# A change to a kernel

A Trainium2 kernel in Tile. Each change is traced through the code before it is run; then its result is given, and at the end why.

## The inputs

From the reference program:

~~~python
kernel_name = 'mk_decoder_postln_d1_seqx_r4_c090d8'
~~~

The reference program's inputs, by name, type and shape:

~~~text
x: float32 [4, 512, 512]
ctx_2048: float32 [4, 64, 512]
L0_attn_Wq: float32 [512, 512]
L0_attn_Wk: float32 [512, 512]
L0_attn_Wv: float32 [512, 512]
L0_attn_Wo: float32 [512, 512]
L0_xattn_ln_w: float32 [512]
L0_xattn_ln_b: float32 [512]
L0_xattn_wq: float32 [2048, 512]
L0_xattn_wq_scale: float32 []
L0_xattn_q_in_scale: float32 [512]
L0_xattn_wqx: float32 [2048, 512]
L0_xattn_wqx_scale: float32 []
L0_xattn_qx_in_scale: float32 [512]
L0_xattn_wk: float32 [1024, 512]
L0_xattn_wk_scale: float32 []
L0_xattn_k_in_scale: float32 [512]
L0_xattn_wv: float32 [1024, 512]
L0_xattn_wv_scale: float32 []
L0_xattn_v_in_scale: float32 [512]
L0_xattn_w_kv_x: float32 [2048, 512]
L0_xattn_qln_w: float32 [128]
L0_xattn_qln_b: float32 [128]
L0_xattn_kln_w: float32 [128]
L0_xattn_kln_b: float32 [128]
L0_xattn_qxln_w: float32 [128]
L0_xattn_qxln_b: float32 [128]
L0_xattn_kxln_w: float32 [128]
L0_xattn_kxln_b: float32 [128]
L0_xattn_wproj: float32 [512, 4096]
L0_xattn_proj_w_scale: float32 []
L0_xattn_proj_in_scale: float32 []
L0_xattn_proj_smooth: float32 [4096]
L0_ffn_w_gate_up: float32 [4096, 512]
L0_ffn_w_down: float32 [512, 2048]
~~~

## The kernel

This version passes the check below. Parts that the changes do not touch are left out, as marked.

~~~python
import math
from contextlib import ExitStack
import concourse.bass as bass
import concourse.tile as tile
from concourse import mybir
from concourse._compat import with_exitstack
from concourse.masks import make_identity
F32 = mybir.dt.float32
BF16 = mybir.dt.bfloat16
I32 = mybir.dt.int32
U16 = mybir.dt.uint16
F32R = mybir.dt.float32r
AF = mybir.ActivationFunctionType
ALU = mybir.AluOpType
AX = mybir.AxisListType
PSUM = bass.MemoryType.PSUM
P = 128
B, S, C = 4, 512, 512
SC = 64
NT = B * S // P
TPB = S // P
KC = C // P
G, HPG, D = 8, 2, 128
NH = G * HPG
F = 2048
FC = F // P
EPS = 1e-5
RND = 1.5 * 2.0**23
LN_W, LN_B = 0, 4
IN_SCALE = 8
SMOOTH = 24
QLN_W, QLN_B, QXLN_W, QXLN_B, KLN_W, KLN_B, KXLN_W, KXLN_B = range(56, 64)
NPAR = 64
WQ_S, WQX_S, WK_S, WV_S, PW_S, PIN_S = range(6)
# ... lines 35 to 53 left out
):
    nc = tc.nc
    sm_scale = 1.0 / math.sqrt(D)
    GP = G // 2
    nc.scalar.preload_act_table_set("natural_log_exp_and_others")
    def pool_in(stack, name, bufs, **kw):
        return stack.enter_context(tc.tile_pool(name=name, bufs=bufs, **kw))
    L, R = dict(side="left", reuse_waits="tile"), dict(side="right", reuse_waits="tile")
# ... lines 62 to 65 left out
    ident = const.tile([P, P], F32, name="ident")
    make_identity(nc, ident)
    nhalf = const.tile([P, 8], F32, name="nhalf")
    nc.vector.memset(nhalf, -0.5)
    x1d = [keep.tile([P, C], F32, name=f"x1d{t}", tag=f"x1d{t}") for t in range(NT)]
    x2d = [keep.tile([P, C], F32, name=f"x2d{t}", tag=f"x2d{t}") for t in range(NT)]
    def load_x(b, src, queue=nc.gpsimd, pool=xres):
        xb = [pool.tile([P, C], F32, name="x", tag="x") for _ in range(TPB)]
        for i in range(TPB):
            queue.dma_start(xb[i], src(b * TPB + i))
        return xb
    def rstd_of(var, scale=1.0):
        n = var.shape[1]
        y = small.tile([P, n], F32, name="rstd", tag=f"rstd{n}")
        nc.gpsimd.tensor_scalar(y, var, scale, EPS, ALU.mult, ALU.add)
        nc.gpsimd.tensor_tensor(y, y, nhalf[:, :n], ALU.pow)
        return y
    def transpose4(dst, src, idn):
        for c in range(4):
            nc.tensor.transpose(dst[:, c, :], src[:, c * P : (c + 1) * P], idn)
    par_t = const.tile([P, NPAR], F32, name="par_t")
    scal_t = const.tile([P, 6], F32, name="scal_t")
    inv_t = const.tile([P, SMOOTH + 2 * NH - IN_SCALE], F32, name="inv_t")
    psc_t = const.tile([P, 1], F32, name="psc_t")
    lsc_t = const.tile([P, 16], F32, name="lsc_t")
    qp_t = const.tile([P, 4], F32, name="qp_t")
    mag_t = const.tile([P, 48], F32, name="mag_t")
    tsc_t = const.tile([P, 2], F32, name="tsc_t")
    tinv_t = const.tile([P, 2], F32, name="tinv_t")
    rest_t = const.tile([P, 4 * G], F32, name="rest_t")
    flag_t = const.tile([P, 1], I32, name="flag_t")
    nrnd = const.tile([P, 1], F32, name="nrnd")
    nc.vector.memset(nrnd, -RND)
    ones = const.tile([P, P], F32, name="ones")
    nc.vector.memset(ones, 1.0)
    ident_h = const.tile([P, P], BF16, name="ident_h")
    nc.vector.tensor_copy(ident_h, ident)
    fqp = hat = lnp = quants = ps_mm = ps_t = ps_s = None
    def open_inputs(stack, right):
        nonlocal fqp, lnp, quants
        fqp = pool_in(stack, "fqp", 1)
        lnp = pool_in(stack, "lnp", 4)
        quants = pool_in(right, "quants", 4, **R)
# ... lines 109 to 111 left out
    class Later:
        def __init__(self):
            self.todo, self.slot = [], 0
        def add(self, ready, due, cost, f):
            at = sum(1 for e in self.todo if e[0] <= self.slot + due)
            self.todo.insert(at, (self.slot + due, self.slot + ready, cost, f))
        def run(self, room):
            for e in list(self.todo):
                due, ready, cost, f = e
                if ready <= self.slot and (room > 0 or due <= self.slot):
                    self.todo.remove(e)
                    room -= cost
                    f()
    later = Later()
    early = []
    def run_early():
        while early:
            early.pop(0)()
    def ln_statistics(t, i, st6, mv):
        nc.vector.bn_stats(st6[:, i, :], t)
        nc.vector.bn_aggr(mv[:, i, :], st6[:, i, :])
    def ln_tiles():
        return [small.tile([P, TPB, k], F32, name=f"x_ln{k}", tag=f"x_ln{k}", bufs=3) for k in (6, 2)]
    def ln_apply(mv, src, dst, then, due=3):
        y = rstd_of(mv[:, :, 1])
        def apply(t):
            nc.vector.tensor_scalar(
                dst[t], src[t], mv[:, t, 0:1], y[:, t : t + 1], ALU.subtract, ALU.mult
            )
            then(t)
        for t in range(TPB):
            later.add(1, due, 0.6, lambda t=t: apply(t))
    def round_later(y, dst, due):
        n = y.shape[1]
        add, ms = later.add, []
        def exponent():
            ms.append(fqp.tile([P, n], BF16, name="fq_m", bufs=2))
            nc.vector.tensor_scalar(
                ms[0].bitcast(U16), y.bitcast(U16), 0x7F80, None, ALU.bitwise_and)
# ... lines 151 to 157 left out
    class Inputs:
        def __init__(self, b, xb=None, then=lambda t: None):
            xb = xb or load_x(b, lambda t: x1d[t], nc.sync)
            xbs[b] = xb
            self.qa = qas[b] = {}
            self.lns = [None] * KC
            self.xh = xh = [hat.tile([P, C], F32, name="xh", tag="hat") for _ in range(TPB)]
            ln = ln_tiles()
            for i in range(TPB):
                later.add(1, 2, 0.9, lambda i=i: ln_statistics(xb[i], i, *ln))
            later.add(1, 2, 0.0, lambda: ln_apply(ln[1], xb, xh, then))
        def turn(self, c):
            pt = ps_t.tile([P, 4, P], F32, name="pt", tag="pt")
            for i in range(TPB):
                nc.tensor.transpose(pt[:, i, :], self.xh[i][:, c * P : (c + 1) * P], ident)
            def copy():
                ln = self.lns[c] = lnp.tile([P, S], F32, name="lnT")
                nc.scalar.activation(
                    ln, pt.rearrange("p i s -> p (i s)"), AF.Identity,
                    scale=par_t[:, LN_W + c : LN_W + c + 1], bias=par_t[:, LN_B + c : LN_B + c + 1],
                )
            early.append(copy)
        def quantise(self, w, c0, due=1):
            def begin():
                if c0 == 0:
                    self.qa[w] = quants.tile([P, KC, S], F32R, name="qa", tag="qa")
                y = fqp.tile([P, 2 * S], BF16, name="fq_y", bufs=4)
                for j in range(2):
                    col = 4 * w + c0 + j
                    nc.scalar.activation(
                        y[:, j * S : (j + 1) * S], self.lns[c0 + j], AF.Copy,
                        scale=inv_t[:, col : col + 1],
                    )
                round_later(y, self.qa[w][:, c0 : c0 + 2, :].rearrange("p c s -> p (c s)"), due)
            early.append(begin)
    wl_d = {
        (gp, w, c): keep.tile([P, 2, C], F32, name="wl_d", tag=f"wl{gp}_{w}_{c}")
        for gp in range(GP) for w in range(3) for c in range(KC)
    }
    wb_d = [keep.tile([P, 8, C], BF16, name="wb_d", tag=f"wb{gp}") for gp in range(GP)]
    kx_d = {(pr, g): keep.tile([P, P], F32, name="kx_d", tag=f"kx{pr}_{g}") for pr in range(2) for g in range(G)}
    vx_d = {(pr, g): keep.tile([P, D], F32, name="vx_d", tag=f"vx{pr}_{g}") for pr in range(2) for g in range(G)}
# ... lines 200 to 208 left out
    w_q, w_k, w_vT, w_o = (wA.tile([P, KC, C], F32, name=n, tag=n) for n in ("wq1", "wk1", "wvT", "wo1"))
    nc.gpsimd.dma_start(par_t, par)
    nc.gpsimd.dma_start(scal_t, scal.broadcast_to([P, 6]))
    def derive_params():
        nc.vector.reciprocal(inv_t, par_t[:, IN_SCALE : SMOOTH + 2 * NH])
        nc.vector.tensor_tensor(
            psc_t, scal_t[:, PIN_S : PIN_S + 1], scal_t[:, PW_S : PW_S + 1], ALU.mult
        )
        for w in range(4):
            nc.vector.tensor_scalar(
                lsc_t[:, 4 * w : 4 * w + 4], par_t[:, IN_SCALE + 4 * w : IN_SCALE + 4 * w + 4],
                scal_t[:, w : w + 1], None, ALU.mult,
            )
        nc.vector.tensor_scalar(qp_t, par_t[:, QLN_W : QXLN_B + 1], sm_scale, None, ALU.mult)
    def act(name):
        return actA.tile([P, 4, C], F32, name=name, tag="act")
    def product(lhs, rhs, n=C):
        ps = psA.tile([P, C], F32, name="psA_", tag="psA")
        for c in range(4):
            nc.tensor.matmul(ps[:, :n], lhsT=lhs(c), rhs=rhs(c), start=(c == 0), stop=(c == 3))
        return ps[:, :n]
    class Feature:
        def __init__(self, b):
            self.b = b
            self.xb = load_x(b, lambda t: x[t * P : (t + 1) * P, :], nc.sync, xA if b == 2 else xres)
        def gram(self):
            self.g = act("gram")
            for r in range(KC):
                yield lambda: product(
                    lambda i: self.xb[i][:, r * P : (r + 1) * P], lambda i: self.xb[i][:, r * P :],
                    C - r * P,
                ), lambda ps: nc.scalar.copy(self.g[:, r, r * P :], ps)
        def gram_by_rows(self):
            self.g = act("gram")
            def products():
                ps = [psA.tile([P, C], F32, name="psA_", tag="psA") for _ in range(KC)]
                for i in range(TPB):
                    for r in range(KC):
                        nc.tensor.matmul(
                            ps[r][:, : C - r * P], lhsT=self.xb[i][:, r * P : (r + 1) * P],
                            rhs=self.xb[i][:, r * P :], start=(i == 0), stop=(i == TPB - 1),
                        )
                return ps
            def copies(ps):
                for r in range(KC):
                    nc.scalar.copy(self.g[:, r, r * P :], ps[r][:, : C - r * P])
            yield products, copies
        def mirror(self, r, at_once=False):
            pt = ps_t.tile([P, 4, P], F32, name="ptA", tag="pt")
            for c in range(r):
                nc.tensor.transpose(pt[:, c, :], self.g[:, c, r * P : (r + 1) * P], ident)
            def copy():
                nc.vector.tensor_copy(
                    self.g[:, r, : r * P], pt[:, :r, :].rearrange("p c s -> p (c s)")
                )
            if at_once:
                copy()
            else:
                early.append(copy)
        def turn(self, i):
            if i == 0:
                self.xT = act("xT")
            turn_rows(self.xb[i], self.xT, i)
        def chain(self, name, lhs, rhs):
            dst = act(name)
            setattr(self, name, dst)
            for f in range(KC)[:: -1 if name == "h" else 1]:
                yield lambda: product(
                    lambda e: lhs[:, e, f * P : (f + 1) * P], lambda e: rhs[:, e, :]
                ), lambda ps: nc.scalar.copy(dst[:, f, :], ps)
        def scores(self):
            self.a = act("a1")
            def softmax(e, ps):
                nm = small.tile([P, 1], F32, name="nm")
                rs = small.tile([P, 1], F32, name="rsum")
                a = self.a[:, e, :]
                nc.vector.tensor_reduce(nm, ps, AX.X, ALU.max)
                nc.vector.tensor_scalar(nm, nm, -0.25, None, ALU.mult)
                nc.scalar.activation(a, ps, AF.Exp, bias=nm, scale=0.25, accum_out=rs)
                def quotients():
                    nc.vector.reciprocal(rs, rs)
                    nc.gpsimd.tensor_scalar(a, a, rs, 1.0, ALU.mult, ALU.mult)
                early.append(quotients)
# ... lines 292 to 295 left out
        def output(self):
            ln, due = ln_tiles(), 2 if self.b + 1 < B else 26
            def add(i, ps):
                nc.vector.tensor_tensor(self.xb[i], ps, self.xb[i], ALU.add)
                later.add(0, due, 0.9, lambda: ln_statistics(self.xb[i], i, *ln))
                if i == TPB - 1:
                    later.add(0, due, 0.0, lambda: ln_apply(ln[1], self.xb, self.xb, store, due + 1))
            def store(i):
                nc.sync.dma_start(x1d[self.b * TPB + i], self.xb[i])
                if i == TPB - 1 and self.b == 0:
                    later.add(0, 1, 0.0, first_inputs)
            for i in range(TPB):
# ... lines 308 to 310 left out
    def turn_rows(src, dst, i):
        pt = ps_t.tile([P, 4, P], F32, name="ptA", tag="pt")
        transpose4(pt, src, ident)
        early.append(lambda: nc.vector.tensor_copy(dst[:, :, i * P : (i + 1) * P], pt))
    def first_inputs():
        done = []
        def then(t):
            done.append(t)
            if len(done) == TPB:
                steps.extend(lambda c=c: new.turn(c) for c in range(KC))
                for w in (2, 3, 0, 1):
                    for c in (0, 2):
                        steps.extend((lambda w=w, c=c: new.quantise(w, c), lambda: None))
        new = Inputs(0, fa[0].xb, then)
    def prepare_linear(gp, w, c):
        gs = slice(2 * gp, 2 * gp + 2)
        r = prep.tile([P, 4, D], F32, name="wr", bufs=WR)
        if w < 2:
            src = wqkv[gs, :, c, QX0 * w : QX0 * w + 256].rearrange("g p n -> p g n")
            nc.sync.dma_start(r.rearrange("p (g h) d -> p g (h d)", g=2), src)
        else:
            for j in range(2):
                src = wqkv[gs, :, c, K0 + j * D : K0 + (j + 1) * D]
                nc.sync.dma_start(r[:, 2 * j : 2 * j + 2, :], src.rearrange("g p n -> p g n"))
        m = 4 if w < 2 else 2
        def center():
            mean = small.tile([P, m], F32, name="w_mean", tag=f"w_mean{m}")
            nc.vector.tensor_reduce(mean, r[:, :m, :], AX.X, ALU.add)
            nc.vector.scalar_tensor_tensor(
                r[:, :m, :], mean.unsqueeze(2).broadcast_to([P, m, D]), -1.0 / D, r[:, :m, :],
                ALU.mult, ALU.add,
            )
            early.append(first)
        def parts():
            for j, n, k in ((0, 4, w),) if w < 2 else ((0, 2, 2), (2, 2, 3)):
                yield (
                    slice(j * D, (j + n) * D), r[:, j : j + n, :].rearrange("p h d -> p (h d)"),
                    lsc_t[:, 4 * k + c : 4 * k + c + 1],
                )
        def first():
            d = prep.tile([P, 2, C], F32R, name="wd", bufs=3)
            for cols, src, scale in parts():
                nc.scalar.activation(d[:, 0, cols], src, AF.Copy, scale=scale)
            later.add(0, 3, 0.7, lambda: second(d))
        def second(d):
            for cols, src, scale in parts():
                nc.vector.scalar_tensor_tensor(
                    d[:, 1, cols], src, scale, d[:, 0, cols].bitcast(F32), ALU.mult, ALU.subtract
                )
            nc.sync.dma_start(wl_d[gp, w, c], d.bitcast(F32))
            finished()
        later.add(LAG, LAG + 4, 1.3, center)
    def prepare_proj(g, j):
        r = prep.tile([P, C], F32, name="wr", bufs=WR)
        nc.sync.dma_start(r, wproj[g, :, j, :])
        def convert():
            d = prep.tile([P, C], BF16, name="wb")
            nc.scalar.copy(d, r)
            nc.sync.dma_start(wb_d[g // 2][:, 4 * (g % 2) + j, :], d)
            nc.gpsimd.tensor_tensor(r, r, d, ALU.subtract)
            later.add(1, 2, 0.0, rest)
        def rest():
            nc.scalar.activation(r, r, AF.Abs, accum_out=rest_t[:, 4 * g + j : 4 * g + j + 1])
            finished()
        later.add(LAG, LAG + 2, 0.0, convert)
    def ternary_mean(w, n, j, i, at):
        r = prep.tile([P, C], F32, name="wr", bufs=WR)
        nc.sync.dma_start(r, w[j, :, i * C : (i + 1) * C])
        def add_up():
            nc.scalar.activation(r, r, AF.Abs, accum_out=mag_t[:, at : at + 1])
            finished()
        later.add(LAG, LAG + 2, 0.0, add_up)
    LAG, WR = 4, 10
    under_way = [0]
    def finished():
        under_way[0] -= 1
    wkv = []
    def load_context(g):
        wkv.append(prep.tile([P, KC, 2 * D], F32, name="wkv"))
        nc.gpsimd.dma_start(wkv[-1], wkvx[g])
    def context(*gs):
        def products(g):
            w = wkv.pop(0)
            pss = [psA.tile([P, C], F32, name="psA_", tag="psA") for _ in range(2)]
            for pr, ps in enumerate(pss):
                for c in range(KC):
                    nc.tensor.matmul(
                        ps[:, : 2 * D], lhsT=ctT[pr][:, c, :], rhs=w[:, c, :],
                        start=(c == 0), stop=(c == KC - 1),
                    )
            if g + 2 < G:
                load_context(g + 2)
            return pss
        def copies(g, pss):
            for pr, ps in enumerate(pss):
                st6 = small.tile([P, 6], F32, name="kx_st")
                mv = small.tile([P, 2], F32, name="kx_mv")
                nc.vector.bn_stats(st6, ps[:, :D])
                nc.vector.bn_aggr(mv, st6)
                kv = prep.tile([P, 2, D], F32, name="kv", bufs=4)
                nc.vector.tensor_copy(kv[:, 1, :], ps[:, D : 2 * D])
                nc.sync.dma_start(vx_d[pr, g], kv[:, 1, :])
                later.add(1, 1, 0.4, lambda pr=pr, ps=ps, mv=mv, kv=kv, y=rstd_of(mv[:, 1:2]): normalise(
                    pr, g, ps, mv, kv, y))
        def normalise(pr, g, ps, mv, kv, y):
            nc.vector.tensor_scalar(kv[:, 0, :], ps[:, :D], mv[:, 0:1], y, ALU.subtract, ALU.mult)
            turned.append((pr, g, kv))
# ... lines 418 to 420 left out
    def turn_context():
        pt = ps_t.tile([P, 4, P], F32, name="ptA", tag="pt")
        todo = turned[:]
        turned.clear()
        for j, (pr, g, kv) in enumerate(todo):
            nc.tensor.transpose(pt[:, j, :], kv[:, 0, :], ident)
        def copy():
            kT = prep.tile([P, 4, P], F32, name="kxT", bufs=1)
            n = len(todo)
            nc.scalar.activation(
                kT[:, :n, :], pt[:, :n, :], AF.Identity,
                scale=par_t[:, KXLN_W : KXLN_W + 1], bias=par_t[:, KXLN_B : KXLN_B + 1],
            )
            for j, (pr, g, kv) in enumerate(todo):
                nc.sync.dma_start(kx_d[pr, g], kT[:, j, :])
        early.append(copy)
    linear_jobs = [
        lambda gp=gp, w=w, c=c: prepare_linear(gp, w, c)
        for gp in range(GP) for w in (2, 0, 1) for c in range(KC)
    ]
    proj_jobs = [lambda g=g, j=j: prepare_proj(g, j) for g in range(G) for j in range(4)]
    side_jobs = [(linear_jobs, proj_jobs)[k % 5 % 2].pop(0) for k in range(len(linear_jobs + proj_jobs))]
    sums = [lambda j=j, i=i: ternary_mean(wgu, 8, j, i, 4 * j + i) for j in range(8) for i in range(4)]
    sums += [lambda j=j, i=i: ternary_mean(wdn, 4, j, i, 32 + 4 * j + i) for j in range(4) for i in range(4)]
    steps = []
    def begin(jobs):
        if jobs:
            under_way[0] += 1
            jobs.pop(0)()
    def run(part, extra=(), own=0.0):
        extra = list(extra)
        for multiply, take in part:
            run_early()
            ps = multiply()
            later.run(3.0 - own - 0.6 * bool(extra))
            if later.slot > 3 and own < 1.0:
                begin(side_jobs)
                if later.slot % 2:
                    begin(sums)
            if extra:
                extra.pop(0)()
            elif steps and own < 0.85:
                steps.pop(0)()
            take(ps)
            later.slot += 1
    in_order = ctx.enter_context(ExitStack())
    in_order.enter_context(tc.manual_schedule(engines={mybir.EngineType.PE}))
# ... lines 468 to 478 left out
    for pr in range(2):
        t = prep.tile([P, KC, 2, SC], F32, name="cT", tag=f"cT{pr}", bufs=1)
# ... lines 481 to 492 left out
    for b in range(B):
        me, nxt = fa[b], fa[b + 1] if b + 1 < B else None
        if nxt:
            run(nxt.gram(), 3 * nothing + [turn_context])
        else:
            run(context(6, 7), (), 1.5)
        if b + 2 < B:
            fa.append(Feature(b + 2))
        run(me.chain("m", me.a, w_o), each(nxt.mirror, (1, 2, 3)) if nxt else ())
        run(me.chain("z", w_vT, me.m), each(me.turn, range(4)) if nxt else [turn_context])
        if nxt:
            run(nxt.chain("h", nxt.g, w_k))
        run(me.output(), (), 0.8)
        if nxt:
            run(nxt.scores(), () if b + 2 < B else each(nxt.turn, range(4)), 0.9)
            if b < 2:
                run(context(2 * b + 2, 2 * b + 3), (), 1.5)
    while under_way[0] or side_jobs or sums or early or steps:
        run_early()
        later.run(3.0)
        begin(side_jobs)
        begin(sums)
        if steps:
            steps.pop(0)()
        later.slot += 1
    in_slots.close()
    tots = []
    def totals():
        for of in (mag_t[:, :32], mag_t[:, 32:], rest_t):
            tots.append(small.tile([P, 1], F32, name="t_tot"))
            nc.vector.tensor_reduce(tots[-1], of, AX.X, ALU.add)
    def totals_of_all():
        pm = ps_mm.tile([P, C], F32, name="pm", tag="mm")
        for j, tot in enumerate(tots):
            nc.tensor.matmul(pm[:, j : j + 1], lhsT=ones, rhs=tot, start=True, stop=True)
        for j, count in enumerate((2 * F * C, F * C)):
            nc.vector.tensor_scalar(tsc_t[:, j : j + 1], pm[:, j : j + 1], 1.0 / count, EPS, ALU.mult, ALU.max)
        nc.vector.reciprocal(tinv_t, tsc_t)
        nc.vector.tensor_scalar(flag_t, pm[:, 2:3], 0.0, None, ALU.not_equal)
# ... lines 532 to 536 left out
    def open_attention(stack, right, wl, v, p, pt, cq, wp, raw):
# ... lines 538 to 545 left out
        wpp = pool_in(stack, "wpp", wp, **L)
        hat = pool_in(stack, "hat", 8 if raw else 4, **L)
        hatk = pool_in(stack, "hatk", 4, **L) if raw else hat
        if raw:
            raws = pool_in(stack, "raws", 1, **L)
# ... lines 551 to 558 left out
    def statistics():
        while fresh:
            unit, w, i, ps = fresh.pop(0)
            n = 2 if w == 2 else 4
            stt = small.tile([P, n, 3], F32, name="qk_st", tag=f"qk_st{n}")
            for j in range(n // 2):
                nc.vector.bn_stats(
                    stt[:, 2 * j : 2 * j + 2, :].rearrange("p a b -> p (a b)"),
                    ps[:, 2 * j * D : (2 * j + 2) * D].rearrange("p (h d) -> p d h", h=2),
                )
            unscaled.append((unit, w, n, ps, rstd_of(stt[:, :, 2], 1.0 / D)))
    def scale(but=0):
        while len(unscaled) > but:
            unit, w, n, ps, y = unscaled.pop(0)
            xn = (hat if n == 4 else hatk).tile([P, n, D], F32, name="xn", tag="hat")
            nc.vector.tensor_tensor(
                xn, ps[:, : n * D].rearrange("p (h d) -> p h d", h=n),
                y.unsqueeze(2).broadcast_to([P, n, D]), ALU.mult,
            )
            unit.xn[w].append(xn)
    def flush():
        statistics()
        scale()
        while early or later.todo:
            run_early()
            later.run(0)
            later.slot += 1
    def head_inv(col):
        at = SMOOTH - IN_SCALE + col
        return inv_t[:, at : at + 1]
    class Unit:
        def __init__(self, u):
            self.b, self.gp = divmod(u, GP)
            self.xn = {0: [], 1: [], 2: []}
            self.qT, self.qxT, self.kT = [], [], []
            self.cq = {}
            self.half = {}
            self.pT = None
            self.kx, self.vx = {}, {}
        def load_linear(self, w):
            ws = [wts.tile([P, 2, C], F32R, name="wl", tag="wl") for _ in range(KC)]
            for c in range(KC):
                nc.sync.dma_start(ws[c].bitcast(F32), wl_d[self.gp, w, c])
            return ws
        def linear(self, w, i):
            if i == 0:
# ... lines 605 to 609 left out
            ps = ps_mm.tile([P, C], F32, name="pl", tag="mm")
            for a, at, n in ((2, 0, 256), (3, 256, 256)) if w == 2 else ((w, 0, C),):
                for c in range(KC):
                    for k in range(2):
                        nc.tensor.matmul(
                            ps[:, at : at + n], lhsT=self.qa[a][:, c, ts],
                            rhs=self.ws[c][:, k, at : at + n],
                            start=(c == 0 and k == 0), stop=(c == KC - 1 and k == 1),
                        )
            fresh.append((self, w, i, ps))
            if w == 2:
                self.val.append(vals.tile([P, 2 * D], F32, name="val"))
                nc.scalar.copy(self.val[i], ps[:, 2 * D :])
        def turn(self, w, j):
            dst, (name, n) = (self.qT, self.qxT, self.kT)[w], turned_as[w]
            if w == 2:
                sc, bi = par_t[:, KLN_W : KLN_W + 1], par_t[:, KLN_B : KLN_B + 1]
            else:
                sc, bi = qp_t[:, 2 * w : 2 * w + 1], qp_t[:, 2 * w + 1 : 2 * w + 2]
            pt = ps_t.tile([P, 4, P], F32, name="pt", tag="pt")
            for i in range(TPB):
                nc.tensor.transpose(pt[:, i, :], self.xn[w][i][:, j, :], ident)
            def copy():
                t = qkp.tile([P, S], F32, name=name, tag=name, bufs=n)
                nc.scalar.activation(
                    t, pt.rearrange("p i s -> p (i s)"), AF.Identity, scale=sc, bias=bi
                )
                dst.append(t)
            early.append(copy)
        def score(self, h, i):
            self.ps = ps_s.tile([P, S], F32, name="ps", tag="pt")
            nc.tensor.matmul(
                self.ps, lhsT=self.qT[h][:, i * P : (i + 1) * P], rhs=self.kT[h // 2],
                start=True, stop=True,
            )
            self.nm = small.tile([P, 1], F32, name="nm")
            nc.vector.tensor_reduce(self.nm, self.ps, AX.X, ALU.max, negate=True)
        def exponents(self):
            self.p = prob.tile([P, S], F32, name="p", tag="p")
            self.rs = small.tile([P, 1], F32, name="rsum")
            nc.scalar.activation(self.p, self.ps, AF.Exp, bias=self.nm, accum_out=self.rs)
        def quotients(self):
            nc.vector.reciprocal(self.rs, self.rs)
            nc.gpsimd.tensor_scalar(self.p, self.p, self.rs, 1.0, ALU.mult, ALU.mult)
        def part(self):
            p2 = planes.tile([P, 2, S], U16, name="p2", bufs=1)
            nc.gpsimd.tensor_copy(p2, self.p.bitcast(U16).rearrange("p (k h) -> p h k", h=2))
            return p2
        def send(self, p2):
            t2 = planes.tile([P, 2 * TPB, P], U16, name="t2", bufs=2)
            nc.sync.dma_start(t2, p2.rearrange("p h k -> p (h k)"), transpose=True)
            return t2
        def receive(self, i, t2):
            self.open_turned()
            nc.scalar.copy(
                self.pT[:, :, i * P : (i + 1) * P].bitcast(U16).rearrange("p c (q h) -> p c q h", h=2),
                t2.rearrange("p (h c) q -> p c q h", h=2),
            )
        def open_turned(self):
            if self.pT is None:
                self.pT = probT.tile([P, TPB, S], F32, name="pT")
        def turn_score(self, i, p):
            self.open_turned()
            pt = ps_t.tile([P, 4, P], F32, name="pt", tag="pt")
            transpose4(pt, p, ident)
            nc.scalar.copy(self.pT[:, :, i * P : (i + 1) * P], pt)
        def value(self, h):
            po = ps_mm.tile([P, S], F32, name="po", tag="mm")
            j = h // 2
            for c in range(TPB):
                nc.tensor.matmul(
                    po, lhsT=self.val[c][:, j * D : (j + 1) * D], rhs=self.pT[:, c, :],
                    start=(c == 0), stop=(c == TPB - 1),
                )
            self.pT = None
            early.append(lambda: self.finish(0, j, h % 2, po))
        def finish(self, half, j, h, po):
            if h == 0:
                self.half[half] = fqp.tile([P, 2 * S], BF16, name="fq_y", bufs=4)
            y = self.half[half]
            inv = head_inv(half * NH + (2 * self.gp + j) * HPG + h)
            nc.scalar.activation(y[:, h * S : (h + 1) * S], po, AF.Copy, scale=inv)
            if h == 1:
                q = catq.tile([P, 2, S], BF16 if parts == 1 else F32R, name="cq")
                round_later(y, q.rearrange("p h s -> p (h s)"), 1)
                self.cq[j, half] = q
        def load_context(self, j):
            g = 2 * self.gp + j
            pr, bh = self.b // 2, (self.b % 2) * SC
            self.kx[j] = cross.tile([P, SC], F32, name="kxT")
            nc.sync.dma_start(self.kx[j], kx_d[pr, g][:, bh : bh + SC])
            self.vx[j] = cross.tile([P, D], F32, name="vx")
            for h in range(HPG):
                nc.sync.dma_start(self.vx[j][h * SC : (h + 1) * SC, :], vx_d[pr, g][bh : bh + SC, :])
        def context_scores(self, j):
            ps = ps_mm.tile([P, S], F32, name="psx", tag="mm")
            for h in range(HPG):
                nc.tensor.matmul(
                    ps[h * SC : (h + 1) * SC, :], lhsT=self.kx[j], rhs=self.qxT[2 * j + h],
                    start=True, stop=True,
                )
            def copy():
                self.sx = cross.tile([P, S], F32, name="sx", tag="pxT", bufs=1)
                nc.scalar.copy(self.sx, ps)
            early.append(copy)
        def context_softmax(self):
            ps = ps_s.tile([P, TPB, P], F32, name="psr", tag="pt")
            transpose4(ps, self.sx, ident)
            mx = small.tile([P, TPB * HPG], F32, name="mx")
            rs = small.tile([P, TPB * HPG], F32, name="rsx")
            ps3 = ps.rearrange("p i (h t) -> p (i h) t", h=HPG)
            wide = lambda t: t.unsqueeze(2).broadcast_to([P, TPB * HPG, SC])
            def exponents():
                p3 = self.p3 = prob.tile([P, TPB * HPG, SC], F32, name="p3", tag="p3", bufs=1)
                nc.vector.tensor_tensor(p3, ps3, wide(mx), ALU.subtract)
                nc.scalar.activation(p3, p3, AF.Exp)
            def quotients():
                nc.vector.reciprocal(rs, rs)
                nc.gpsimd.tensor_tensor(self.p3, self.p3, wide(rs), ALU.mult)
            later.add(1, 1, 0.7, lambda: nc.vector.tensor_reduce(mx, ps3, AX.X, ALU.max))
            later.add(1, 1, 0.7, exponents)
            later.add(2, 2, 0.7, lambda: nc.vector.tensor_reduce(rs, self.p3, AX.X, ALU.add))
            later.add(2, 2, 0.2, quotients)
        def context_turn(self):
            pt = ps_t.tile([P, 4, P], F32, name="pt", tag="pt")
            transpose4(pt, self.p3.rearrange("p a t -> p (a t)"), ident)
            def copy():
                self.pxT = cross.tile([P, S], F32, name="pxT", tag="pxT", bufs=1)
                nc.scalar.copy(self.pxT, pt.rearrange("p i s -> p (i s)"))
            early.append(copy)
        def context_values(self, j):
            for h in range(HPG):
                po = ps_mm.tile([P, S], F32, name="po", tag="mm")
                hs = slice(h * SC, (h + 1) * SC)
                nc.tensor.matmul(po, lhsT=self.vx[j][hs, :], rhs=self.pxT[hs, :], start=True, stop=True)
                early.append(lambda h=h, po=po: self.finish(1, j, h, po))
        def load_out(self, pairs=()):
            if parts == 1:
                wb = wpp.tile([P, 8, C], BF16, name="wb", tag="wp")
                nc.sync.dma_start(wb, wb_d[self.gp])
                self.wp = [(wb[:, k, :],) for k in range(8)]
                return
            self.wp = [None] * 8
            for k in (4 * j + 2 * half + h for j, half in pairs for h in range(HPG)):
                r = wpp.tile([P, C], F32, name="wr", tag="wr", bufs=1)
                nc.sync.dma_start(r, wproj[2 * self.gp + k // 4, :, k % 4, :])
                w = wpp.tile([P, 2, C], F32R, name="wp", tag="wp")
                nc.scalar.copy(w[:, 0, :], r)
                nc.vector.tensor_tensor(w[:, 1, :], r, w[:, 0, :].bitcast(F32), ALU.subtract)
                self.wp[k] = w[:, 0, :], w[:, 1, :]
        def out(self, i, pairs, first=True, last=True):
            if first:
                self.pp[i] = ps_mm.tile([P, C], F32, name="pp", tag="mm")
            pp = self.pp[i]
            terms = [
                (self.cq[j, half][:, h, i * P : (i + 1) * P], w)
                for j, half in pairs for h in range(HPG) for w in self.wp[4 * j + 2 * half + h]
            ]
            for n, (q, w) in enumerate(terms):
                nc.tensor.matmul(
                    pp, lhsT=q, rhs=w, start=(first and n == 0), stop=(last and n == len(terms) - 1)
                )
            if not last:
                return
            done = self.gp == GP - 1 and pairs[-1] == (1, 0)
            xb = xbs[self.b]
            if i == 0 and done:
                self.ln = ln_tiles()
            def add():
                nc.vector.scalar_tensor_tensor(xb[i], pp, psc_t, xb[i], ALU.mult, ALU.add)
                if done:
                    later.add(0, 2, 0.9, lambda: ln_statistics(xb[i], i, *self.ln))
                if done and i == TPB - 1:
                    later.add(0, 2, 0.0, lambda: ln_apply(self.ln[1], xb, xb, store))
            def store(t):
                nc.sync.dma_start(x2d[self.b * TPB + t], xb[t])
            later.add(1, 1, 0.8, add)
    PAIRS = (0, 0), (0, 1), (1, 1), (1, 0)
    gu, dn = [], []
    ternary = [(wgu, j, 0) for j in range(8)] + [(wdn, j, 1) for j in range(4)]
    tern_d = [keep.tile([P, 4 * C], BF16, name="tern_d", tag=f"tern{k}") for k in range(12)]
    def prepare_ternary(k, part):
        src, j, mean = ternary[k]
        cols = slice(part * C, (part + 1) * C)
        r = raws.tile([P, C], F32, name="raw")
        nc.sync.dma_start(r, src[j][:, cols])
        def last():
            nc.vector.tensor_scalar(r, r, -1.0, RND, ALU.max, ALU.add)
            early.append(finish)
        def finish():
            t = raws.tile([P, C], BF16, name="tern")
            nc.scalar.activation(t, r, AF.Identity, bias=nrnd)
            nc.sync.dma_start(tern_d[k][:, cols], t)
        later.add(1, 2, 0.3, lambda: nc.vector.tensor_scalar(
            r, r, tinv_t[:, mean : mean + 1], 1.0, ALU.mult, ALU.min))
        later.add(2, 3, 0.3, last)
    NU = B * GP
    xbs[0] = load_x(0, lambda t: x1d[t], nc.sync)
    units = {0: Unit(0)}
    inputs_of = {}
    in_slots = ExitStack()
    in_slots.enter_context(tc.manual_schedule(engines={
        mybir.EngineType.DVE, mybir.EngineType.Activation, mybir.EngineType.Pool}))
    def warm(*pieces):
        run_early()
        for f, *a in pieces:
            f(*a)
        statistics()
        scale(1)
        later.run(0)
        later.slot += 1
    me = units[0]
    for i in range(TPB):
        warm((me.linear, 2, i))
    for i in range(TPB):
        warm((me.linear, 1, i), *[[(totals,)], [(totals_of_all,)], [], []][i])
    for i, (w, j) in enumerate(((2, 0), (2, 1), (1, 0), (1, 1))):
        warm((me.linear, 0, i), (me.turn, w, j))
    units[1] = Unit(1)
    warm((me.turn, 1, 2), (units[1].linear, 2, 0))
    warm((me.turn, 1, 3))
    warm((me.turn, 0, 0))
    def plan(u):
        me, last, nxt = units[u], units.get(u - 1), units.get(u + 1)
        pl = {s: [] for s in range(16)}
        def add(s, f, *a):
            pl[s].append(lambda: f(*a))
        if nxt:
            for s, w, i in LINEARS[u == 0 :]:
                add(s, nxt.linear, w, i)
        if u == 0:
            for j in range(1, 4):
                add(j, me.turn, 0, j)
        else:
            add(0, me.turn, 0, 3)
            for j in range(4):
                add(1 + j, me.turn, 1, j)
        if nxt:
            for s, w, j in TURNS:
                add(s, nxt.turn, w, j)
        for j, (l, a, r, t, v) in enumerate(CONTEXT):
            add(l, me.load_context, j)
            add(a, me.context_scores, j)
            add(r, me.context_softmax)
            add(t, me.context_turn)
            add(v + (not nxt), me.context_values, j)
        if last:
            if nxt:
                add(1, last.load_out)
            last.pp = {}
            for i, s in enumerate(OUT if nxt else (5, 9)):
                add(s, last.out, i, PAIRS)
        if not (me.gp == GP - 2 and me.b + 1 < B) and len(prepared) < 12:
            for part in range(4):
                add(4 * part, prepare_ternary, len(prepared), part)
            prepared.append(u)
        b = me.b + 1
        if me.gp == GP - 2 and b < B:
            add(0, lambda: inputs_of.update({b: Inputs(b)}))
            for c in range(KC):
                add(5 + c, lambda c=c: inputs_of[b].turn(c))
            quants_at = ((6, 2, 0, 3), (8, 2, 2, 3), (10, 3, 0, 3), (12, 3, 2, 2), (14, 0, 0, 5))
        elif me.gp == GP - 1 and b < B:
            quants_at = ((2, 0, 2, 3), (4, 1, 0, 3), (7, 1, 2, 3))
        else:
            quants_at = ()
        for s, *how in quants_at:
            add(s, lambda how=how: inputs_of[b].quantise(*how))
        return pl
    prepared = []
    LINEARS = (
        (0, 2, 0), (1, 2, 1), (2, 2, 2), (4, 2, 3), (5, 0, 0), (6, 0, 1), (8, 0, 2), (9, 0, 3),
        (10, 1, 0), (12, 1, 1), (13, 1, 2), (14, 1, 3),
    )
    TURNS = (10, 2, 0), (12, 2, 1), (13, 0, 0), (14, 0, 1), (15, 0, 2)
    CONTEXT = (1, 4, 5, 9, 10), (6, 8, 9, 13, 14)
    OUT = 6, 8, 9, 12
    BY_DMA = (0, 1)
    scored = []
    parted = []
    on_way = []
    heads = []
    for u in range(NU):
        if 0 < u < NU - 1:
            units[u + 1] = Unit(u + 1)
        me = units[u]
        pl = plan(u)
        for s in range(16):
            h, i = divmod(s, TPB)
            run_early()
            me.score(h, i)
            scale()
            if parted:
                m, k, p2 = parted.pop()
                on_way.append((m, k, m.send(p2)))
            at = 3 if u < NU - 1 else 2
            if i == at and heads:
                me.exponents()
                m, k = heads.pop(0)
                m.value(k)
            if scored and scored[0][0] == later.slot - 2:
                m, *k = scored.pop(0)[1:]
                m.turn_score(*k)
            if i != at or u + h == 0:
                me.exponents()
            if i not in BY_DMA or u == NU - 1:
                scored.append((later.slot, me, i, me.p))
            if i == TPB - 1:
                heads.append((me, h))
            for f in pl[s]:
                f()
            later.run(0.9)
            me.quotients()
            if i in BY_DMA and u < NU - 1:
                parted.append((me, i, me.part()))
            statistics()
            later.run(0.9)
            if on_way and i in (0, 1) and (u or h or i == 3):
                m, *a = on_way.pop(0)
                m.receive(*a)
            later.slot += 1
            if u == NU - 1 and s == 0:
                right.close()
                right = ctx.enter_context(ExitStack())
                wf = pool_in(ctx, "wf", 1, **R)
                units[u - 1].load_out()
                wpp = pool_in(right, "wpp_end", 1, **R)
                catq_end = pool_in(right, "catq_end", 4, **R)
                me.load_out()
                for k in range(12):
                    t = wf.tile([P, 4 * C], BF16, name=f"tern_{k}", tag=f"tern_{k}")
                    nc.sync.dma_start(t, tern_d[k])
                    (gu if k < 8 else dn).append(t)
            if u == NU - 1 and s == 3:
                catq = catq_end
    me, last = units[NU - 1], units[NU - 2]
    me.pp = {}
    run_early()
    for m, *a in on_way:
        m.receive(*a)
    for n, (_, m, *k) in enumerate(scored):
        m.turn_score(*k)
        last.out(2 + n, PAIRS)
    later.run(9)
    me.value(3)
    later.slot += 1
    run_early()
    later.run(0)
    for i in range(3):
        me.out(i, PAIRS[:3], True, False)
    later.slot += 1
    for _ in range(3):
        run_early()
        later.run(9)
        later.slot += 1
    for i in range(TPB):
        if i == 3:
            me.out(i, PAIRS)
        else:
            me.out(i, PAIRS[3:], False, True)
    flush()
    in_slots.close()
    right.close()
    st.close()
    inputs.close()
    def feed_forward():
        with ExitStack() as st:
            pool = lambda name, bufs, **kw: st.enter_context(tc.tile_pool(name=name, bufs=bufs, **kw))
            act = pool("act", 3, reuse_waits="tile")
            ps_h = pool("ps_h", 5, space=PSUM)
            ps_f = pool("ps_f", 1, space=PSUM)
            ps_d = pool("ps_d", 2, space=PSUM)
            def largest(src, name):
                sc = small.tile([P, 1], F32, name=name)
                nc.vector.tensor_reduce(sc, src, AX.X, ALU.max, apply_absolute_value=True)
                return sc
            def factors(sc, name, w_scale):
                inv = small.tile([P, 1], F32, name=f"{name}_inv")
                ds = small.tile([P, 1], F32, name=f"{name}_ds")
                nc.vector.tensor_scalar(sc, sc, EPS, 1.0 / 127.0, ALU.max, ALU.mult)
                nc.vector.reciprocal(inv, sc)
                nc.vector.tensor_tensor(ds, sc, w_scale, ALU.mult)
                return inv, ds
            def integers(dst, tmp, src, inv, engine=nc.gpsimd):
                engine.tensor_scalar(tmp, src, inv, RND, ALU.mult, ALU.add)
                engine.tensor_scalar(dst, tmp, 1.0, -RND, ALU.mult, ALU.add)
            class Token:
                def __init__(self, t):
                    self.t = t
                    self.x = xres.tile([P, C], F32, name="x", tag="x")
                    nc.sync.dma_start(self.x, x2d[t])
                def scale_in(self):
                    self.inv, self.ds = factors(largest(self.x, "xi_sc"), "xi", tsc_t[:, 0:1])
                def round_in(self):
                    self.xi = act.tile([P, C], BF16, name="xi_i")
                    integers(self.xi, act.tile([P, C], F32, name="xi_r"), self.x, self.inv)
                def turn_in(self):
                    self.xiT = act.tile([P, KC, P], BF16, name="xiT")
                    if self.t > 0:
                        nc.sync.dma_start(self.xiT, self.xi, transpose=True)
                        return
                    pt = ps_f.tile([P, 4, P], BF16, name="ptf")
                    transpose4(pt, self.xi, ident_h)
                    nc.scalar.copy(self.xiT, pt)
                def up(self, j):
                    if j == 0:
                        self.h = act.tile([P, F], F32, name="h")
                    pg = ps_h.tile([P, C], F32, name="pg", tag="ph")
                    pu = ps_h.tile([P, C], F32, name="pu", tag="ph")
                    for ps, w in ((pg, gu[2 * j]), (pu, gu[2 * j + 1])):
                        for c in range(KC):
                            nc.tensor.matmul(
                                ps, lhsT=self.xiT[:, c, :], rhs=w[:, c * C : (c + 1) * C],
                                start=(c == 0), stop=(c == KC - 1),
                            )
                    hj = self.h[:, j * C : (j + 1) * C]
                    nc.scalar.activation(hj, pg, AF.Silu, scale=self.ds)
                    nc.vector.scalar_tensor_tensor(hj, pu, self.ds, hj, ALU.mult, ALU.mult)
                def largest_mid(self, k):
                    sc = largest(self.h[:, 2 * k * C : 2 * (k + 1) * C], f"hi_sc{k}")
                    if k == 0:
                        self.sc = sc
                    else:
                        nc.vector.tensor_tensor(sc, sc, self.sc, ALU.max)
                        self.inv2, self.ds2 = factors(sc, "hi", tsc_t[:, 1:2])
                def round_mid(self, k):
                    if k == 0:
                        self.hi, self.hiT = act.tile([P, F], BF16, name="hi_i"), []
                    cs = slice(2 * k * C, 2 * (k + 1) * C)
                    integers(
                        self.hi[:, cs], self.h[:, cs], self.h[:, cs], self.inv2,
                        nc.vector if self.t == NT - 1 and k else nc.gpsimd,
                    )
                def turn_mid(self, k):
                    ht = act.tile([P, 8, P], BF16, name="hiT", bufs=4)
                    nc.sync.dma_start(ht, self.hi[:, 2 * k * C : 2 * (k + 1) * C], transpose=True)
                    self.hiT.append(ht)
                def down(self):
                    self.pd = ps_d.tile([P, C], F32, name="pd", tag="pd")
                    for f in range(FC):
                        nc.tensor.matmul(
                            self.pd, lhsT=self.hiT[f // 8][:, f % 8, :],
                            rhs=dn[f // 4][:, (f % 4) * C : (f % 4 + 1) * C],
                            start=(f == 0), stop=(f == FC - 1),
                        )
                def add(self):
                    nc.vector.scalar_tensor_tensor(self.x, self.pd, self.ds2, self.x, ALU.mult, ALU.add)
                    st6 = small.tile([P, 6], F32, name="y_st")
                    self.mv = small.tile([P, 2], F32, name="y_mv")
                    nc.vector.bn_stats(st6, self.x)
                    nc.vector.bn_aggr(self.mv, st6)
                    self.y = rstd_of(self.mv[:, 1:2])
                def finish(self):
                    nc.vector.tensor_scalar(
                        self.x, self.x, self.mv[:, 0:1], self.y, ALU.subtract, ALU.mult
                    )
                    nc.sync.dma_start(out[self.t * P : (self.t + 1) * P, :], self.x)
            toks = {t: Token(t) for t in range(4)}
            for t in range(2):
                toks[t].scale_in()
                toks[t].round_in()
                toks[t].turn_in()
            for t in range(NT + 3):
                me, later = toks.get(t), toks.get(t + 2)
                last, back, done = toks.get(t - 1), toks.get(t - 2), toks.get(t - 3)
                if t + 4 < NT:
                    toks[t + 4] = Token(t + 4)
                if done:
                    done.add()
                if last and t <= NT:
                    last.round_mid(1)
                    last.turn_mid(1)
                for j in range(4):
                    if me:
                        me.up(j)
                    if j == 0 and later:
                        later.scale_in()
                        later.round_in()
                        later.turn_in()
                    if j == 1 and me:
                        me.largest_mid(0)
                    if j == 2 and done:
                        done.finish()
                if back:
# ... lines 1094 to 1103 left out
    with tc.If(rest > 0):
# ... lines 1105 to 1109 left out
        for b in range(B):
# ... lines 1111 to 1115 left out
            for w in range(4):
                for c in (0, 2):
                    new.quantise(w, c)
                    flush()
            for gp in range(GP):
                me = Unit(b * GP + gp)
                me.pp = {}
                for w in (2, 0, 1):
                    for i in range(TPB):
                        me.linear(w, i)
                        flush()
                    for j in range(2 if w == 2 else 4):
                        me.turn(w, j)
                        flush()
# ... lines 1130 to 1154 left out
def _layout(i):
    import numpy as np
    def a(name):
        return np.asarray(i[name])
    def xa(name):
        return a("L0_xattn_" + name)
    def cols(v):
        return v.reshape(-1, P).T
    def heads(w, n):
        return w.reshape(G, n, KC, P).transpose(0, 3, 2, 1)
    cx = a("ctx_2048").reshape(2, 2, SC, KC, P).transpose(0, 4, 3, 1, 2)
    kvx = xa("w_kv_x").reshape(2, G * D, C)
# ... lines 1167 to 1199 left out
    }
    return {k: np.ascontiguousarray(v) for k, v in arrays.items()}
def kernel(**inputs):
    import concourse.bacc as _bacc
# ... lines 1204 to 1206 left out
    args = [
        nc.dram_tensor(name, v.shape, mybir.dt.from_np(v.dtype), kind="ExternalInput").ap()
        for name, v in arrays.items()
    ]
    args.append(nc.dram_tensor("out_0_dram", (B * S, C), F32, kind="ExternalOutput").ap())
    with tile.TileContext(nc) as tc:
        decoder_layer(tc, *args)
    r = _run(nc, [arrays], core_ids=[0])
    return r.results[0]["out_0_dram"].reshape(B, S, C)
~~~

## The check

Each version is built for the chip and then run in the instruction-level simulator with its race detector on. The run must end, and the outputs must be finite and agree with the reference within bounds. A version can fail by a data race, a semaphore race, a deadlock, NaN or inf, wrong values, a read of memory that it has not written, or a refusal by the build. The simulator fills memory that was never written with NaN and refuses most reads of bytes that still belong to an earlier tile. Tile gives a tile its slot at its first write; tiles of one tag take their slots in the order in which the code first writes them, while other ready work may be reordered; a deadlock over slots is found when the kernel is built.

## Change 1, to the kernel above

~~~diff
--- before.py
+++ after.py
@@ -835,7 +835,7 @@
         def add(s, f, *a):
             pl[s].append(lambda: f(*a))
         if nxt:
-            for s, w, i in LINEARS[u == 0 :]:
+            for s, w, i in (LINEARS_2 if halved(u) else LINEARS)[u == 0 :]:
                 add(s, nxt.linear, w, i)
         if u == 0:
             for j in range(1, 4):
@@ -857,7 +857,7 @@
             if nxt:
                 add(1, last.load_out)
             last.pp = {}
-            for i, s in enumerate(OUT if nxt else (5, 9)):
+            for i, s in enumerate((5, 7, 9, 11) if halved(u) else OUT if nxt else (5, 9)):
                 add(s, last.out, i, PAIRS)
         if not (me.gp == GP - 2 and me.b + 1 < B) and len(prepared) < 12:
             for part in range(4):
@@ -881,10 +881,19 @@
         (0, 2, 0), (1, 2, 1), (2, 2, 2), (4, 2, 3), (5, 0, 0), (6, 0, 1), (8, 0, 2), (9, 0, 3),
         (10, 1, 0), (12, 1, 1), (13, 1, 2), (14, 1, 3),
     )
+    LINEARS_2 = (
+        (0, 2, 0), (1, 2, 1), (3, 2, 2), (5, 2, 3), (7, 0, 0), (8, 0, 1), (9, 0, 2), (11, 0, 3),
+        (12, 1, 0), (13, 1, 1), (13, 1, 2), (15, 1, 3),
+    )
     TURNS = (10, 2, 0), (12, 2, 1), (13, 0, 0), (14, 0, 1), (15, 0, 2)
     CONTEXT = (1, 4, 5, 9, 10), (6, 8, 9, 13, 14)
     OUT = 6, 8, 9, 12
-    BY_DMA = (0, 1)
+    def halved(u):
+        return u % GP == 3 and u < NU - GP
+    def by_dma(u):
+        if u == NU - 1:
+            return ()
+        return (0,) if halved(u) else (0, 1)
     scored = []
     parted = []
     on_way = []
@@ -902,7 +911,7 @@
             if parted:
                 m, k, p2 = parted.pop()
                 on_way.append((m, k, m.send(p2)))
-            at = 3 if u < NU - 1 else 2
+            at = 2 if u == NU - 1 or halved(u) else 3
             if i == at and heads:
                 me.exponents()
                 m, k = heads.pop(0)
@@ -912,7 +921,7 @@
                 m.turn_score(*k)
             if i != at or u + h == 0:
                 me.exponents()
-            if i not in BY_DMA or u == NU - 1:
+            if i not in by_dma(u):
                 scored.append((later.slot, me, i, me.p))
             if i == TPB - 1:
                 heads.append((me, h))
@@ -920,11 +929,11 @@
                 f()
             later.run(0.9)
             me.quotients()
-            if i in BY_DMA and u < NU - 1:
+            if i in by_dma(u):
                 parted.append((me, i, me.part()))
             statistics()
             later.run(0.9)
-            if on_way and i in (0, 1) and (u or h or i == 3):
+            if on_way and i in (0,1) and (u or h or i == 3):
                 m, *a = on_way.pop(0)
                 m.receive(*a)
             later.slot += 1
~~~

### Trace

1. The hunks in order.
- Hunk 1: `LINEARS_2 if halved(u) else LINEARS` moves `nxt.linear` calls, touching `ps_mm` tag "mm", `fresh`, `hat`.
- Hunk 2: `last.out` slots become (5, 7, 9, 11) for halved units; "mm" banks, `last.cq`.
- Hunk 3: new names `LINEARS_2`, `halved`, `by_dma`; `BY_DMA` goes.
- Hunk 4: `at` becomes 2 for halved units, moving `m.value(k)`.
- Hunk 5: `scored.append` under `i not in by_dma(u)`.
- Hunk 6: `parted.append` under `i in by_dma(u)`; the receive test changes only its spacing, `(0,1)`.

2. Names and ranges. GP = 4, NU = 4*4 = 16. `halved(u)` needs u % 4 == 3 and u < 12, so u = 3, 7, 11. `by_dma` returns (0,) there, () at u = 15, else (0, 1). The functions are defined before the unit loop, and `plan` is called only inside that loop. No printed use of `BY_DMA` remains. This closes on definition order.

3. Linears for u = 3, next unit 4. Is every product scaled before its turn? w = 2 is issued at slots 0, 1, 3, 5; turn (2, 0) is at 10. w = 0 is at 7, 8, 9, 11; `statistics()` of slot 11 makes the last entry, `scale()` of slot 12 writes its `xn`, and turn (0, 0) is at 13. w = 1 is at 12, 13, 13, 15; its last `xn` comes from `scale()` in slot 0 of unit 4, before `add(1 + j, me.turn, 1, j)` at slot 1. The two products of slot 13 are both emptied by `statistics()` and the next `scale()`. The unit's inputs `qa[0]` and `qa[1]` are scheduled from slots 2, 4 and 7, and these products move later than before, apart from the pair (1, 2) remaining at 13. The unseen part of `linear` is not judged. Order closes.

4. Outs. `last.load_out` runs at slot 1. With `at` = 2 the last head's value is issued at slot 2 instead of 3, and `finish` is queued in `early` for slot 3. The first `out` moves from 6 to 5, which keeps the same distance of three slots. `round_later` is partly left out, but the distance is unchanged, and every `pp[i]` is still started by `first`. No fault is found here.

5. Ordinary units, the hand-off of probabilities. Unit 2, head h: `part` of i = 0 at slot 4h and of i = 1 at 4h+1; `send` at 4h+1 and 4h+2. Receive pops one entry at the end of slots with i = 0 or 1. At 4h+4 it takes (h, 0); at 4h+5 the queue is [(h, 1), (h+1, 0)] and (h, 1) is taken. `turn_score` for i = 2, 3 runs at 4h+4 and 4h+5. `value` runs at 4h+7, for head 3 at slot 2 of unit 3. So `on_way` holds two entries when the next unit begins, and each `pT` gets its four blocks before `value` sets `self.pT = None`.

6. Unit 3, head 0. At slot 0: turn of (u2 h3, 2); receive of (u2 h3, 0); part of (u3 h0, 0). At slot 1: send of (u3 h0, 0), turn of (u2 h3, 3), receive of (u2 h3, 1). At slot 2: `value` for u2 h3, complete. Is the earlier `at` = 2 safe on entry? Yes: all four blocks were issued in slots 0 and 1.

7. Unit 3, slots 3 to 6. Slot 3 turns (h0, 1), scored at slot 1, opening u3's `pT`. Slot 4 turns (h0, 2) and receives (h0, 0); `part` makes (h1, 0). Slot 5 sends (h1, 0), so `on_way` is [(h1, 0)], and turns (h0, 3). Does the receive at slot 5 stay idle? `if on_way and i in (0,1)` is true with i = 1, so `m.receive(0, t2)` writes h1's block. `open_turned` finds `self.pT` not None, since `value(0)` comes only at slot 6. Columns 0:128 of head 0's `pT` are therefore replaced by head 1's probabilities. The value product is finite but wrong.

8. Middle and last heads of unit 3. After `value(0)`, slot 7 turns (h1, 1) into a new `pT`; slot 8 turns (h1, 2) with `on_way` empty; slot 9 sends and receives (h2, 0) into h1's `pT`; slot 10 multiplies. Head 2 likewise takes head 3's block at slot 13 and is used at 14. For head 3, slot 15 turns block 1; unit 4's slots 0 and 1 turn blocks 2 and 3. The (h3, 0) block was already spent at slot 13, so what writes columns 0:128 of this last tile?

9. Unit 4 closes that question. Slot 0: `on_way` is empty. Slot 1: send of (u4 h0, 0), then receive, but m is unit 4, which opens its own `pT`. Slot 3 (`at` = 3) pops (u3, 3) from `heads` and runs `value(3)`. Its matmuls read `rhs=self.pT[:, c, :]`, all S = 512 columns. `pT` for u3 h3 was written only at columns 128:512. The columns 0:128 of each c belong to an earlier tile of that pool slot or were never written. Ordering cannot supply the missing write; no instruction makes it.

10. Slots of `probT`. Unit 4's `pT` is first written at its slot 1, while u3 h3's tile is last read at slot 3, so two tiles are live. The `probT` count is set in the left-out lines of `open_attention`, through its `pt` argument. With two slots the build goes on to the run. With one slot, the ACT copy at slot 1 would wait for a PE product issued at slot 3. PE and ACT are held in written order, and later scores need banks freed by later exponents behind that copy, so the build could find a cycle. The printed lines do not decide the count.

11. Onward. Unit 4 keeps the one-entry shift: slot 4 receives (h0, 1), slot 5 receives (h1, 0) into head 0's tile before `value` at slot 7. Wrong values would spread. The other accesses of `t2` and `p2` are one send per part, within their tags' counts of 2 and 1.

12. Ranking. The wrong blocks of step 7 would surface only at the final comparison. The missing block of step 9 stops the simulator at the read, during unit 4, on every schedule that reaches it. A slot deadlock at build is possible if `probT` has one slot. The forecast is a refused read of bytes that `pT` never received, with deadlock and wrong values behind it.

Verdict before the run: it reads memory that it has not written, or goes out of bounds (chance of passing: 3 in 100).

### Result

The version read memory that it had not written, or went out of bounds.

~~~text
RuntimeError: Attempt to read data for sbuf tensor pT_6000 (id: 1208) accessed memory that's potentially conflicting with
  - pT_5789 (line 670, id: 1166)
~~~

## Trying a fix

Step 9 found this: the read of `pT_6000` (id 1208) meets columns 0:128, which still belong to `pT_5789` (id 1166) of line 670. Blocks sent by halved units are received at i = 1, one head early. Each must wait for the slot whose i equals its own block number.

~~~diff
--- before.py
+++ after.py
@@ -934,5 +934,5 @@
             statistics()
             later.run(0.9)
-            if on_way and i in (0,1) and (u or h or i == 3):
+            if on_way and i == on_way[0][1] and (u or h or i == 3):
                 m, *a = on_way.pop(0)
                 m.receive(*a)
~~~

In unit 3, slots 0 and 1 take unit 2's blocks 0 and 1; slots 4, 8 and 12 and unit 4's slot 0 take block 0 of heads 0 to 3. Slot 1 of unit 4 receives nothing; units 14 and 15 keep their old order. At most two `t2` tiles are live. The moved copies could expose a PSUM or `hat` cycle, or wrong values hidden until now, but the receives only move later, ahead of each `value`. Chance of passing: 88 in 100.

The patched version passed the check.

The run confirms that the patched version passes; it was not run on a chip. Testing `on_way[0][1]` cures the fault: each received block reaches its own head's `pT` before `value`. All of the change stays, and block 0 of each head is received in the slot that it had before the change. The try says of all blocks sent by halved units that they were received one head early. In unit 3 this holds for heads 1 to 3 only: head 0's block was received at slot 4, into its own `pT`, and was then overwritten. The new linear and `out` slots passed only together with the patch, so alone they are not proven.

## Why change 1 failed

The deciding rule is the check's refusal to read bytes that still belong to an earlier tile: no ordering stands in for a write that no instruction makes.

Before the change, two sends per head kept a backlog, so the pop at i = 1 took the older head's block. One send per head removes it.

By the code, a chip would multiply wrong probabilities (not run).

The trace in hindsight. The forecast was right. Steps 7 to 9 decided it, and a recount of them gives the same slots.

Step 3 is incomplete where it says "scheduled from slots 2, 4 and 7": the first half of `qa[0]` is queued at slot 14 of the previous unit. Step 10 left a build deadlock open; the run got past the build, which settles that, though the `probT` count stays unprinted. Steps 3, 4 and 10 partly rest on left-out lines.

The overwritten block of step 7 is absent from the patched version too, since (h1, 0) waits until slot 8.

To carry over. When a change alters how many entries per round enter a queue that is popped at fixed slots, run the pushes and pops through a full round and the next unit, and check that each popped entry lands in its own round's tile.
